# A change to a kernel

A Trainium2 kernel in raw Bass. Each change is traced through the code before it is run; then its result is given, and at the end why.

## The inputs

From the reference program:

~~~python
kernel_name = 'mk_pixart_seq_d2_seqx_r8_5bef21'
~~~

The reference program's inputs, by name, type and shape:

~~~text
x: float32 [4, 512, 128]
cond_1024: float32 [4, 128]
ctx_768: float32 [4, 32, 96]
L0_xcond_ln1_w: float32 [128]
L0_xcond_ln1_b: float32 [128]
L0_xcond_g1_w: float32 [128, 128]
L0_xcond_g1_b: float32 [128]
L0_xcond_b1_w: float32 [128, 128]
L0_xcond_b1_b: float32 [128]
L0_xcond_ln2_w: float32 [128]
L0_xcond_ln2_b: float32 [128]
L0_xcond_g2_w: float32 [128, 128]
L0_xcond_g2_b: float32 [128]
L0_xcond_b2_w: float32 [128, 128]
L0_xcond_b2_b: float32 [128]
L0_xcond_sa_wq: float32 [128, 1024]
L0_xcond_sa_wkv: float32 [128, 2048]
L0_xcond_sa_wo: float32 [1024, 128]
L0_xcond_sa_bo: float32 [128]
L0_xcond_ca_lnc_w: float32 [96]
L0_xcond_ca_lnc_b: float32 [96]
L0_xcond_ca_wq: float32 [128, 1024]
L0_xcond_ca_wkv: float32 [96, 2048]
L0_xcond_ca_wo: float32 [1024, 128]
L0_xcond_ca_bo: float32 [128]
L0_xcond_ff_w1: float32 [128, 512]
L0_xcond_ff_b1: float32 [512]
L0_xcond_ff_w2: float32 [512, 128]
L0_xcond_ff_b2: float32 [128]
L1_xcond_n1_w: float32 [128, 256]
L1_xcond_n1_b: float32 [256]
L1_xcond_n2_w: float32 [128, 256]
L1_xcond_n2_b: float32 [256]
L1_xcond_n3_w: float32 [128, 256]
L1_xcond_n3_b: float32 [256]
L1_xcond_q1: float32 [128, 1024]
L1_xcond_k1: float32 [128, 1024]
L1_xcond_v1: float32 [128, 1024]
L1_xcond_o1_w: float32 [1024, 128]
L1_xcond_o1_b: float32 [128]
L1_xcond_q2: float32 [128, 1024]
L1_xcond_k2: float32 [96, 1024]
L1_xcond_v2: float32 [96, 1024]
L1_xcond_o2_w: float32 [1024, 128]
L1_xcond_o2_b: float32 [128]
L1_xcond_ff_w1: float32 [128, 1024]
L1_xcond_ff_b1: float32 [1024]
L1_xcond_ff_w2: float32 [512, 128]
L1_xcond_ff_b2: float32 [128]
~~~

## The kernel

This version passes the check below. Parts that the changes do not touch are left out, as marked.

~~~python
from contextlib import ExitStack
import numpy as np
import concourse.bass as bass
from concourse import mybir
F32 = mybir.dt.float32
F32R = mybir.dt.float32r
ALU = mybir.AluOpType
ACT = mybir.ActivationFunctionType
AX_X = mybir.AxisListType.X
B, N, D = 4, 512, 128
H, DH = 16, 64
J, CD = 32, 96
P = 128
QT = N // P
KT = N // P
MID = H * DH
PAIRS = H // 2
FC = 4
TILES = 2 * QT
# ... lines 20 to 22 left out
S_BANKS = 2
P_SLOTS = 12
# ... lines 25 to 29 left out
KEEP = [("wo", PAIRS * D), ("f2", FC * D)]
CTXW = [("ck", MID), ("cv", MID)]
N_COLS = (8 + FC, 6 + 2 * FC)
N_ROWS = (3 * D + 2 * CD, 3 * D)
def spans(parts):
    out, at = {}, 0
    for name, n in parts:
# ... lines 37 to 42 stand in the diff
    return variant != "last", variant != "first"
def make_plan(rope, variant):
    own, prev = shape(variant)
# ... lines 46 to 107 stand in the diff
        return EVACUATE[step[2]]
    return "av"[step[1] % 2]
SIGNALS = {
    "pj_full": lambda s: s[0] in ("turn", "v", "q", "k", "r", "cq", "gate", "up"),
    "acc_full": lambda s: (s[0] == "out" and s[1] == QT - 1) or (s[0] == "cout" and s[1] == QT - 1)
    or (s[0] == "fout" and s[1] == FC - 1),
    "chain": lambda s: CHAIN * (s[0] == "norm"),
    "xn_made": lambda s: s[0] == "norm",
    "h_full": lambda s: s[0] == "turn",
    "h_hi_made": lambda s: s[0] == "turn",
    "h_lo_made": lambda s: s[0] == "turn",
    "v_act": lambda s: s[0] == "v" and s[1] % 2 == 0,
    "v_dve": lambda s: s[0] == "v" and s[1] % 2 == 1,
    "shuffled": lambda s: s[0] == "rot_cq",
# ... lines 122 to 129 stand in the diff
    "t_full": lambda s: s[0] in ("t", "ct"),
    "pt_act": lambda s: s[0] in ("t_copy", "ct_copy") and evacuator(s) == "a",
    "pt_dve": lambda s: s[0] in ("t_copy", "ct_copy") and evacuator(s) == "v",
    "recip_made": lambda s: s[0] == "recip",
    "r_in_made": lambda s: s[0] == "recip",
    "r_made": lambda s: s[0] == "r",
    "av_done": lambda s: s[0] == "av",
# ... lines 137 to 141 left out
    "c_max": lambda s: s[0] == "cs",
    "c_sub": lambda s: s[0] == "cs",
    "c_exp": lambda s: s[0] == "cexp",
    "c_summed": lambda s: s[0] == "csum",
    "c_inv": lambda s: s[0] == "csum",
    "c_norm": lambda s: s[0] == "csum",
# ... lines 148 to 158 stand in the diff
            first, full = (sum(int(count(s)) for s in plans[v]) for v in ("first", "full"))
            self.per_pass[name] = (first, full)
    def before(self, name):
        first, full = self.per_pass[name]
        if self.variant == "first":
# ... lines 164 to 181 stand in the diff
    with ExitStack() as top:
        def sb(name, shape, dt=F32, stack=top):
            return stack.enter_context(nc.sbuf_tensor(name, shape, dt))
        ident = sb("ident", [P, P])
        arena = sb("arena", [P, 20, N])
        probs = arena[:, 0:P_SLOTS, :]
        probsT = arena[:, P_SLOTS:P_SLOTS + 8, :]
# ... lines 189 to 197 left out
        k_hi = sb("k_hi", [P, 2, 2, N], F32R)
        k_lo = sb("k_lo", [P, 2, 2, N], F32R)
# ... lines 200 to 206 left out
        c_probs = sb("c_probs", [P, 2, N])
        c_probsT = sb("c_probsT", [P, 2, N])
# ... lines 209 to 226 left out
        def bank(name):
            return top.enter_context(nc.psum_tensor(name, [P, N], F32))
        s_bank = [bank(f"s_bank{i}") for i in range(S_BANKS)]
        acc_bank = bank("acc_bank")
        t_bank = [bank(f"t_bank{i}") for i in range(2)]
        pj_bank = [bank(f"pj_bank{i}") for i in range(2)]
        o_bank = bank("o_bank")
        for li in range(2):
            with ExitStack() as lay:
# ... lines 236 to 241 left out
                f2 = lsb("f2", [P, FC, D])
                cols = lsb("cols", [P, N_COLS[li]])
# ... lines 244 to 251 left out
                    env["rot_b"] = lsb("rot_b", [P, 2, N])
                    env["cqT"] = lsb("cqT", [P, 2, N])
# ... lines 254 to 256 left out
                    env["cqT"] = lsb("cqT", [P, 4, N])
# ... lines 258 to 279 left out
def setup(nc, li, rope, e, ctx_in, cond_in, tables, w128, w96, colp, rowp):
    raw, ident, v_sb, oT, condT = e["raw"], e["ident"], e["v_sb"], e["oT"], e["condT"]
    w_hi, w_lo, wo, f2, cols, bias_rows = e["w_hi"], e["w_lo"], e["wo"], e["f2"], e["cols"], e["bias_rows"]
    vecs, vw = e["vecs"], e["vw"]
    s_bank, t_bank, pj_bank, o_bank = e["s_bank"], e["t_bank"], e["pj_bank"], e["o_bank"]
    acc_bank = e["acc_bank"]
# ... lines 286 to 292 left out
        elif name in setup_at:
# ... lines 294 to 309 left out
    with ExitStack() as st:
# ... lines 311 to 326 left out
        def _(sp):
# ... lines 328 to 333 left out
            sp.dma_start(cols[:, :], colp).then_inc(small_in, 16)
# ... lines 335 to 338 left out
            sp.dma_start(wo[:, :, :].rearrange("p c d -> p (c d)"), w128[:, a:a + PAIRS * D]).then_inc(keep_in, 16)
# ... lines 340 to 358 left out
        def _(act):
# ... lines 360 to 384 left out
            if not rope:
                act.wait_ge(kw_full, 1)
                for i, bk in enumerate((s_bank[0], s_bank[1], acc_bank, o_bank)):
# ... lines 388 to 392 left out
                    ins.then_inc(kw_hi_made, 1)
        @block.vector
        def _(dve):
# ... lines 396 to 401 left out
            if rope:
# ... lines 403 to 408 left out
                dve.tensor_scalar(ctx_n, ctx_sb, e["mv"][:, 0, 0:1], e["rstd"][:, 0:1],
                                  ALU.subtract, ALU.mult).then_inc(ctx_step, 1)
# ... lines 411 to 432 left out
            else:
                for n in range(3):
                    dve.tensor_scalar(vecs[:, :, 2 * n], A[:, 8 * n:8 * n + B], cols[:, 2 * n:2 * n + 1], 1.0,
                                      ALU.add, ALU.add).then_inc(ada_step, 1)
                    dve.tensor_scalar(vecs[:, :, 2 * n + 1], A[:, 8 * n + 4:8 * n + 4 + B],
                                      cols[:, 2 * n + 1:2 * n + 2], None, ALU.add).then_inc(ada_step, 1)
            if rope:
                dve.wait_ge(kT_full, 1)
                cos, sin = (e["rope_cs"][:, i, 0:J].unsqueeze(1).broadcast_to([P, 4 * B, J]) for i in range(2))
                for i in range(2):
# ... lines 443 to 445 left out
                    dve.stream_shuffle(kT2[:, 4 * i:4 * i + 4, :].rearrange("p c n -> p (c n)"),
                                       pj_bank[i][:, :], SWAP).then_inc(kT_step, 1)
# ... lines 448 to 455 left out
            for i, (n, _) in enumerate(SPLIT[li]):
                dve.wait_ge(hi_made, i + 1)
                dve.tensor_tensor(w_lo[n][:, :], part(n), w_hi[n][:, :].bitcast(F32), ALU.subtract).then_inc(lo_made, 1)
            if not rope:
                for i, bk in enumerate((s_bank[0], s_bank[1], acc_bank, o_bank)):
# ... lines 461 to 467 left out
                    ins.then_inc(kw_lo_made, 1)
        @block.tensor
        def _(pe):
# ... lines 471 to 483 left out
            ins.then_inc(ada_full, 1)
# ... lines 485 to 487 left out
            for c in range(PAIRS):
                ins = pe.matmul(s_bank[c // 4][:, (c % 4) * P:(c % 4 + 1) * P], cv[0:CD, c * P:(c + 1) * P],
                                ctxT[0:CD, :], start=True, stop=True)
            ins.then_inc(vT_full, 1)
            for c in range(PAIRS):
                ins = pe.matmul(pj_bank[c // 4][:, (c % 4) * P:(c % 4 + 1) * P], ck[0:CD, c * P:(c + 1) * P],
                                ctxT[0:CD, :], start=True, stop=True)
            ins.then_inc(kT_full, 1)
            if not rope:
                cq = part("cq")
                for c in range(PAIRS):
                    ins = pe.transpose(t_bank[c // 4][:, (c % 4) * P:(c % 4 + 1) * P], cq[:, c * P:(c + 1) * P],
                                       ident[:, :])
                ins.then_inc(wqT_full, 1)
# ... lines 502 to 507 left out
            for odd in range(2):
                r = slice(DH * odd, DH * odd + DH)
                for c in range(PAIRS):
                    bk = (t_bank if odd else pj_bank)[c // 4]
                    ins = pe.matmul(bk[:, (c % 4) * P:(c % 4 + 1) * P], vcT[r, c, :], co[r, c, :],
                                    start=True, stop=True)
            ins.then_inc(vw_full, 1)
            if not rope:
                pe.wait_ge(ada_step, 6)
                for odd in range(2):
                    r = slice(DH * odd, DH * odd + DH)
                    for c in range(PAIRS):
                        bk = (s_bank[0], s_bank[1], acc_bank, o_bank)[2 * odd + c // 4]
                        ins = pe.matmul(bk[:, (c % 4) * P:(c % 4 + 1) * P], wqT[r, c, :], kT[r, c, :],
                                        start=True, stop=True)
                ins.then_inc(kw_full, 1)
def batch_loop(nc, li, rope, e, src, dst):
    ident, v_sb, oT, probs, probsT = e["ident"], e["v_sb"], e["oT"], e["probs"], e["probsT"]
    h_f, xn, h_hi, h_lo = e["h_f"], e["xn"], e["h_hi"], e["h_lo"]
    h2_f, xn2, h2_hi, h2_lo = e["h2_f"], e["xn2"], e["h2_hi"], e["h2_lo"]
    q_hi, q_lo, k_hi, k_lo = e["q_hi"], e["q_lo"], e["k_hi"], e["k_lo"]
# ... lines 529 to 533 left out
    cols, bias_rows, cqT, c_probs, c_probsT = e["cols"], e["bias_rows"], e["cqT"], e["c_probs"], e["c_probsT"]
    w_hi, w_lo, wo, f2 = e["w_hi"], e["w_lo"], e["wo"], e["f2"]
    s_bank, t_bank, pj_bank = e["s_bank"], e["t_bank"], e["pj_bank"]
    o_bank, acc_bank = e["o_bank"], e["acc_bank"]
    plans = {v: make_plan(rope, v) for v in ("first", "full", "last")}
    with ExitStack() as st:
        def sem(name):
            return st.enter_context(nc.semaphore(f"l{li}_{name}"))
        S = {name: sem(name) for name in SIGNALS}
        x_loaded, x_new_free = sem("x_loaded"), sem("x_new_free")
        def passes(eng, run):
            run(Pass(plans, "first", 0))
            with eng.Fori(1, B) as b:
# ... lines 547 to 568 stand in the diff
        block = st.enter_context(nc.Block())
        @block.sync
        def _(sp):
            rows = "b (t p) d -> b p t d"
            flat = "b p t d -> (b p) t d"
            sp.sem_inc(x_new_free, 16)
            sp.dma_start(x_sb[:, :, :], src.rearrange(rows, p=P)[0]).then_inc(x_loaded, 16)
            sp.wait_ge(S["bias0_made"], 1)
            sp.dma_start(x_sb[:, :, :], src.rearrange(rows, p=P)[1]).then_inc(x_loaded, 16)
# ... lines 578 to 584 left out
            for b in (B - 2, B - 1):
                sp.wait_ge(S["added"], 3 * b + 3)
                sp.dma_start(dst.rearrange(rows, p=P)[b], x_new[:, :, :]).then_inc(x_new_free, 16)
            sp.wait_ge(x_new_free, 16 * (B + 1))
        @block.gpsimd
        def _(pool):
            def bias(w, n):
                pool.wait_ge(S["xn_made"], w.at("xn_made", "norm", n))
                if n == 0 and w.prev:
                    pool.wait_ge(S["added"], w.at("added", "res", 0))
                x, out, made = (x_sb, x_res, "bias0_made") if n == 0 else (x_new, x_new, "biased")
                pool.tensor_tensor(out[:, :, :], x[:, :, :], bias_rows[:, n, :].unsqueeze(1).broadcast_to([P, QT, D]),
# ... lines 597 to 609 stand in the diff
                pool.tensor_tensor(r_in[:, :, :, :].rearrange("p t h d -> p h t d"),
                                   recips[:, :].rearrange("p (h t) -> p h t", h=2).unsqueeze(3).broadcast_to(shape4),
                                   e["ones"][:, 0:1].unsqueeze(2).unsqueeze(3).broadcast_to(shape4),
                                   ALU.mult).then_inc(S["r_in_made"], 1)
            def cross_norm(w, u):
                pool.wait_ge(S["c_inv"], w.at("c_inv", "csum", u))
                p4 = c_probs[:, u % 2, :].rearrange("p (h k) -> p h k", k=J)
# ... lines 617 to 631 left out
        def _(pe):
            def claim(w, *step):
                old = w.ring(PJ_KINDS, step)[1]
# ... lines 635 to 641 left out
            def turn_norm(w, n):
                pe.wait_ge(S["xn_made"], w.at("xn_made", "norm", n))
                claim(w, "turn", n)
                x = xn if n == 0 else xn2
                for t in range(QT):
                    ins = pe.transpose(pj(w, "turn", n)[:, t * P:(t + 1) * P], x[:, t, :], ident[:, :])
                ins.then_inc(S["pj_full"], 1)
            def project(w, step, weight, chunk):
                norm = {"q": 0, "k": 0, "cq": 1, "f": 2}[weight]
                pe.wait_ge(S["h_lo_made"], w.at("h_lo_made", "turn", norm))
                claim(w, *step)
                cs = slice(chunk * P, chunk * P + P)
# ... lines 654 to 656 left out
            def values(w, j):
                half, kt = j // KT, j % KT
                pe.wait_ge(S["h_lo_made"], w.at("h_lo_made", "turn", 0))
                claim(w, "v", j)
                ts, cs = slice(kt * P, kt * P + P), slice(half * N, half * N + N)
                three(pj(w, "v", j)[:, :], h_hi[:, ts], h_lo[:, ts], w_hi["v"][:, cs], w_lo["v"][:, cs]
                      ).then_inc(S["pj_full"], 1)
            def recip_rows(w, p):
                pe.wait_ge(S["r_in_made"], w.at("r_in_made", "recip", p))
                claim(w, "r", p)
                for t in range(QT):
                    ins = pe.transpose(pj(w, "r", p)[:, t * P:(t + 1) * P],
                                       r_in[:, t, :, :].rearrange("p h d -> p (h d)"), ident[:, :])
                ins.then_inc(S["pj_full"], 1)
            def claim_s(w, *step):
                old = w.ring(("s", "cs"), step)[1]
                if old:
                    if old[0] == "s":
                        pe.wait_ge(S["exp_made"], w.at("exp_made", "exp", *old[1:]))
                    else:
# ... lines 677 to 684 stand in the diff
                      k_hi[:, c % 2, head, :], k_lo[:, c % 2, head, :]).then_inc(S["s_full"], 1)
            def claim_t(w, *step):
                old = w.ring(("t", "ct"), step)[1]
                if old:
                    name = "pt_act" if evacuator(old) == "a" else "pt_dve"
                    pe.wait_ge(S[name], w.at(name, *copied(old)))
# ... lines 691 to 700 stand in the diff
                                       probs[:, tile(p, head, t), kt * P:(kt + 1) * P], ident[:, :])
# ... lines 702 to 716 stand in the diff
                                    probsT[:, KT * head + k, :], start=(k == 0), stop=(k == KT - 1))
                ins.then_inc(S["av_done"], 1)
            def out_rows(w, t):
                if t == 0:
                    pe.wait_ge(S["o_made"], w.at("o_made", "o", -1))
                for g in range(PAIRS):
                    ins = pe.matmul(acc_bank[:, t * P:(t + 1) * P], oT[:, g, t * P:(t + 1) * P], wo[:, g, :],
                                    start=(g == 0), stop=(g == PAIRS - 1))
                if t == QT - 1:
                    ins.then_inc(S["acc_full"], 1)
            def cross_scores(w, u):
                claim_s(w, "cs", u)
                if rope:
                    pe.wait_ge(S["rope_add"], w.at("rope_add", "rot_cq", 2 * u + 1))
                    pe.wait_ge(S["diag_made"], w.at("diag_made", "load", 0))
                    for t in range(QT):
                        for j in range(2):
                            ins = pe.matmul(s_of(w, "cs", u)[:, t * P:(t + 1) * P], cqT[:, j, t * P:(t + 1) * P],
                                            e["k_diag"][:, 2 * u + j, :], start=(j == 0), stop=(j == 1))
                    ins.then_inc(S["s_full"], 1)
                else:
                    pe.wait_ge(S["h_lo_made"], w.at("h_lo_made", "turn", 1))
# ... lines 739 to 741 left out
                    three(s_of(w, "cs", u)[:, :], h2_hi[:, ts], h2_lo[:, ts], kwh, kwl).then_inc(S["s_full"], 1)
            def turn_cross(w, u):
                pe.wait_ge(S["c_norm"], w.at("c_norm", "csum", u))
                claim_t(w, "ct", u)
                for j in range(4):
                    ins = pe.transpose(t_of(w, "ct", u)[:, j * P:(j + 1) * P],
                                       c_probs[:, u % 2, j * P:(j + 1) * P], ident[:, :])
                ins.then_inc(S["t_full"], 1)
            def cross_out(w, u):
                if u == 0:
                    pe.wait_ge(S["added"], w.at("added", "res", 0))
                name = "pt_act" if evacuator(("ct", u)) == "a" else "pt_dve"
                pe.wait_ge(S[name], w.at(name, "ct_copy", u))
                for j in range(4):
                    t, g = (j, u) if rope else (u, j)
                    first, last = (u == 0 and j == 0, u == QT - 1) if rope else (j == 0, j == 3)
                    ins = pe.matmul(acc_bank[:, t * P:(t + 1) * P], c_probsT[:, u % 2, j * P:(j + 1) * P],
                                    vw[:, bass.ds(w.b - 1, 1), g, :].rearrange("p b d -> p (b d)"),
                                    start=first, stop=last, skip_group_check=rope)
                if u == QT - 1:
                    ins.then_inc(S["acc_full"], 1)
                else:
                    ins.then_inc(S["c_done"], 1)
            def ff_out(w, i):
                if i == 0:
                    pe.wait_ge(S["added"], w.at("added", "res", 1))
# ... lines 768 to 779 stand in the diff
                    if kind == "turn":
                        turn_norm(w, i)
                    elif kind == "v":
                        values(w, i)
                    elif kind in ("q", "k", "cq"):
# ... lines 785 to 808 left out
        def blocks_out(eng, w, step):
            made = (step[0][:-5],) + step[1:]
            eng.wait_ge(S["t_full"], w.at("t_full", *made))
            bank = t_of(w, *made)[:, :]
            if step[0] == "ct_copy":
                u = step[1]
                if u >= 2:
# ... lines 816 to 831 stand in the diff
            def norm_hi(w, n):
# ... lines 833 to 843 stand in the diff
                else:
                    act.wait_ge(S["pj_full"], w.at("pj_full", x, c))
                    full = pj(w, x, c)[:, :]
# ... lines 847 to 881 stand in the diff
            def run(w):
                for step in w.plan:
                    kind, i = step[0], step[1]
                    if kind == "turn":
# ... lines 886 to 893 stand in the diff
                        act.copy(*blocks_out(act, w, step)).then_inc(S["pt_act"], 1)
                    elif kind == "r":
                        act.wait_ge(S["pj_full"], w.at("pj_full", "r", i))
                        if w.has("o", i - 1):
                            act.wait_ge(S["o_made"], w.at("o_made", "o", i - 1))
                        act.copy(r_sb[:, :], pj(w, "r", i)[:, :]).then_inc(S["r_made"], 1)
                    elif kind == "cexp":
                        act.wait_ge(S["c_sub"], w.at("c_sub", "cs", i))
                        act.activation(c_probs[:, i % 2, :], c_probs[:, i % 2, :], ACT.Exp).then_inc(S["c_exp"], 1)
# ... lines 903 to 906 left out
        def _(dve):
            def norm(w, n):
# ... lines 909 to 911 left out
                else:
                    dve.wait_ge(S["added"], w.at("added", "res", n - 1))
# ... lines 914 to 916 left out
                for t in range(QT):
                    ins = dve.bn_aggr(mv[:, t, :], stats[:, t, :])
                ins.then_inc(S["chain"], 1)
                inverse_root(dve, mv[:, :, 1], var_eps[:, :], half_var[:, :], sq[:, :], rstd[:, :], S["chain"],
                             w.at("chain", "norm", n) - CHAIN + 1)
                for t in range(QT):
                    ins = dve.tensor_scalar(out[:, t, :], x[:, t, :], mv[:, t, 0:1], rstd[:, t:t + 1],
                                            ALU.subtract, ALU.mult)
                ins.then_inc(S["xn_made"], 1)
            def scale_shift(w, n):
                f, hi, lo = (h_f, h_hi, h_lo) if n == 0 else (h2_f, h2_hi, h2_lo)
                vec = vec_own[:, 0:2] if n == 0 else vec_prev[:, 2 * n - 2:2 * n]
                dve.wait_ge(S["pj_full"], w.at("pj_full", "turn", n))
                dve.tensor_scalar(f[:, :], pj(w, "turn", n)[:, :], vec[:, 0:1], vec[:, 1:2],
                                  ALU.mult, ALU.add).then_inc(S["h_full"], 1)
                dve.wait_ge(S["h_hi_made"], w.at("h_hi_made", "turn", n))
                dve.tensor_tensor(lo[:, :], f[:, :], hi[:, :].bitcast(F32), ALU.subtract).then_inc(S["h_lo_made"], 1)
            def rotate(w, step):
# ... lines 935 to 946 stand in the diff
                shuffle = dve.stream_shuffle(b2, bank[:, :], SWAP)
                if kind == "rot_cq":
                    shuffle.then_inc(S["shuffled"], 1)
                    dve.wait_ge(S["shuffled"], w.at("shuffled", *step))
# ... lines 951 to 983 stand in the diff
                if u >= 2:
                    dve.wait_ge(S["t_full"], w.at("t_full", "ct", u - 2))
                sv = s_of(w, "cs", u)[:, :].rearrange("p (h k) -> p h k", k=J)
                dve.tensor_reduce(c_negmax[:, u, :], sv, AX_X, ALU.max, negate=True).then_inc(S["c_max"], 1)
                dve.wait_ge(S["c_max"], w.at("c_max", "cs", u))
                dve.tensor_tensor(c_probs[:, u % 2, :].rearrange("p (h k) -> p h k", k=J), sv,
                                  c_negmax[:, u, :].unsqueeze(2).broadcast_to([P, H, J]), ALU.add
# ... lines 991 to 997 left out
            def add_residual(w, n):
                dve.wait_ge(S["acc_full"], w.before("acc_full") + n + 1)
                if n == 0:
                    dve.wait_ge(S["bias0_made"], w.before("bias0_made"))
                    dve.wait_ge(x_new_free, w.b * 16)
                else:
                    dve.wait_ge(S["biased"], w.at("biased", "bias", n))
# ... lines 1005 to 1007 left out
            def run(w):
# ... lines 1009 to 1012 left out
                for step in w.plan:
                    kind, i = step[0], step[1]
                    if kind == "norm":
                        norm(w, i)
                    elif kind == "turn":
                        scale_shift(w, i)
                    elif kind == "v" and i % 2 == 1:
# ... lines 1020 to 1027 stand in the diff
                        dve.tensor_reduce(negmax[:, n % NM:n % NM + 1], s_of(w, *step)[:, :], AX_X, ALU.max,
                                          negate=True).then_inc(S["max_made"], 1)
                    elif kind in ("t_copy", "ct_copy") and evacuator(step) == "v":
                        dve.tensor_copy(*blocks_out(dve, w, step)).then_inc(S["pt_dve"], 1)
                    elif kind == "recip":
# ... lines 1033 to 1043 left out
                    elif kind == "cs":
                        cross_max(w, i)
                    elif kind == "csum":
                        cross_sum(w, i)
# ... lines 1048 to 1057 stand in the diff
            passes(dve, run)
def rope_tables():
    inv = (1.0 / np.float32(10000.0) ** (np.arange(0, DH, 2, dtype=np.float32) / np.float32(DH))).astype(np.float32)
    ang = np.arange(N, dtype=np.float32)[None, :] * inv[:, None]
# ... lines 1062 to 1107 left out
~~~

## The check

Each version is built for the chip and then run in the instruction-level simulator with its race detector on. The run must end, and the outputs must be finite and agree with the reference within bounds. A version can fail by a data race, a semaphore race, a deadlock, NaN or inf, wrong values, a read of memory that it has not written, or a refusal by the build. The simulator fills memory that was never written with NaN and refuses most reads of bytes that still belong to an earlier tile.

## Change 1, to the kernel above

~~~diff
--- before.py
+++ after.py
@@ -37,6 +37,21 @@
         out[name] = (at, n)
         at += n
     return out, at
+START = -8
+PAIR_STEPS = TILES
+T_LAG = 5
+AV_LAG = 1.5
+PAIR_TIMES = {
+    "rope": {"q": -7.5, "rot_q": -6.9, "k": -6.5, "rot_k": -5.9, "hi_q": -3.7, "lo_q": -2.9,
+             "hi_k": (-2.7, -1.7), "lo_k": (-1.9, -0.9)},
+    "plain": {"q": -7.5, "hi_q": -6.8, "lo_q": -5.9, "k": -6.5, "hi_k": (-5.8, -5.7), "lo_k": (-4.9, -4.8)},
+    "rope first": {"q": -4.8, "rot_q": -4.2, "k": -3.8, "rot_k": -3.2, "hi_q": -1.8, "lo_q": -1.4,
+                   "hi_k": (-1, -0.9), "lo_k": (-0.8, -0.7)},
+    "plain first": {"q": -4.8, "hi_q": -4.5, "lo_q": -4.3, "k": -3.8, "hi_k": (-3, -2.9), "lo_k": (-2.8, -2.7)},
+}
+V_TIMES = (-0.6, 2.6, 3.6, 5.6, 11.6, 12.6, 13.6, 19.6)
+CQ_TIMES = (0.6, 1.6)
+SLOT_GROUP = [g % 3 for g in range(H - 1)] + [1]
 EVACUATE = "aaaaaaaa"
 CHAIN = 12
 def shape(variant):
@@ -46,62 +61,56 @@
     steps = []
     def add(t, *step):
         steps.append((t, len(steps), step))
+    for p in range(-3, PAIRS):
+        if not (own if p >= 0 else prev):
+            continue
+        t = PAIR_STEPS * p
+        pair = []
+        for s in range(TILES):
+            pair += [(s, "s", p, s), (s + 0.3, "exp", p, s)]
+        at = PAIR_TIMES["rope" if rope else "plain"]
+        early = PAIR_TIMES["rope first" if rope else "plain first"] if p == 0 else at
+        for name, when in early.items():
+            if name in ("hi_k", "lo_k"):
+                pair += [(when[head], name, p, head) for head in range(2)]
+            elif rope or not name.startswith("rot"):
+                pair += [(when, name, p)]
+        for i in range(TILES):
+            pair += [(T_LAG + i + 0.1, "t", p, i), (T_LAG + i + 0.2, "t_copy", p, i)]
+        for k in range(KT):
+            pair += [(T_LAG + KT + AV_LAG + k, "av", p, k)]
+        pair += [(TILES + 1, "recip", p), (T_LAG + 7, "r", p), (T_LAG + KT + AV_LAG + 3.5, "o", p)]
+        for when, *step in pair:
+            if START <= t + when < START + PAIR_STEPS * PAIRS:
+                add(t + when, *step)
     if own:
-        add(-16, "norm", 0)
-        add(-12.5, "turn", 0)
+        add(START + 0.01, "norm", 0)
+        add(START + 2.5, "turn", 0)
         for j in range(2 * KT):
-            add(-10 + j if j < KT else -3 + 0.7 * (j - KT), "v", j)
-        add(-6, "q", 0), add(-5.9, "k", 0)
-        if rope:
-            add(-5.5, "rot_q", 0), add(-5.2, "rot_k", 0)
-        add(-4.5, "split_q", 0), add(-4, "split_k", 0)
-        add(10, "bias", 0)
-        for c in range(PAIRS):
-            for s in range(TILES):
-                add(8 * c + s, "s", c, s), add(8 * c + s + 0.3, "exp", c, s)
-            if c + 1 < PAIRS:
-                t = 8 * c
-                add(t + 0.5, "q", c + 1), add(t + 1.5, "k", c + 1)
-                if rope:
-                    add(t + 1.6, "rot_q", c + 1), add(t + 2.6, "rot_k", c + 1)
-                add(t + (3.5 if rope else 1.7), "split_q", c + 1)
-                add(t + (4.5 if rope else 2.7), "split_k", c + 1)
+            add(V_TIMES[j], "v", j)
+        add(16, "bias", 0)
     if prev:
-        add(-15.5, "av", -2, KT - 1), add(-15.4, "o", -2)
         add(-3.9, "load", 0)
-    pairs = ([-1] if prev else []) + (list(range(PAIRS - 1)) if own else [])
-    for p in pairs:
-        t = -16 if p < 0 else 8 * p + 8
-        add(t + 1.1, "recip", p), add(t + 5.4, "r", p)
-        for i in range(TILES):
-            add(t + i + 0.1, "t", p, i), add(t + i + 0.2, "t_copy", p, i)
-            if i >= 5:
-                add(t + i + 0.4, "av", p, i - 5)
-        if p < PAIRS - 2:
-            t = -7.5 if p < 0 else t + 9.3
-            add(t, "av", p, KT - 1), add(t + 0.5, "o", p)
-    if prev:
         for t in range(QT):
-            add(2 * t + 1.2, "out", t)
-        add(8.3, "res", 0)
-        add(8.4, "norm", 1), add(13.2, "turn", 1), add(9, "bias", 1)
+            add(6.5 + t, "out", t)
+        add(10.8, "res", 0), add(10.9, "norm", 1), add(14.5, "turn", 1), add(11.5, "bias", 1)
         for u in range(QT):
-            t = 18.2 + 4 * u if rope else 15 + 3 * u
+            t = 15 + 4 * u if rope else 15.5 + 3 * u
             if rope:
                 for j in range(2):
-                    add(t + 0.6 + j, "cq", 2 * u + j), add(t + 1.7 + j, "rot_cq", 2 * u + j)
-                t += 4.5
+                    add(t + CQ_TIMES[j], "cq", 2 * u + j), add(t + CQ_TIMES[j] + 0.95, "rot_cq", 2 * u + j)
+                t += 5.2
             add(t, "cs", u), add(t + 1, "cexp", u), add(t + 2, "csum", u)
             add(t + 4, "ct", u), add(t + 4.4, "ct_copy", u), add(t + 6, "cout", u)
-        t = 41 if rope else 30.9
-        add(t, "res", 1), add(t + 0.1, "norm", 2), add(t + 4.5, "turn", 2), add(t + 0.7, "bias", 2)
+        t = 39 if rope else 32
+        add(t, "res", 1), add(t + 0.1, "norm", 2), add(t + 3.5, "turn", 2), add(t + 0.7, "bias", 2)
+        t = 45.35 if rope else 37.35
         for i in range(FC):
-            t = (47.2 + 4 * i) if rope else 35 + 8 * (i // 2) + 3.3 * (i % 2)
-            add(t + 0.6, "gate", i)
+            add(t + 0.01 * i, "gate", i)
             if not rope:
-                add(t + 1, "up", i)
-            add(t + 3.6, "fout", i)
-        add(t + 4.5, "res", 2)
+                add(t + 0.01 * i, "up", i)
+            add(t + 1 + i, "fout", i)
+        add(t + 5.5, "res", 2)
     return [step for _, _, step in sorted(steps)]
 def evacuator(step):
     if step[0].startswith("t"):
@@ -122,8 +131,8 @@
     "sin_mul": lambda s: s[0] in ("rot_q", "rot_k"),
     "rope_mul": lambda s: s[0].startswith("rot"),
     "rope_add": lambda s: s[0].startswith("rot"),
-    "qk_hi": lambda s: {"split_q": 1, "split_k": 2}.get(s[0], 0),
-    "qk_lo": lambda s: {"split_q": 1, "split_k": 2}.get(s[0], 0),
+    "qk_hi": lambda s: s[0] in ("hi_q", "hi_k"),
+    "qk_lo": lambda s: s[0] in ("lo_q", "lo_k"),
     "s_full": lambda s: s[0] in ("s", "cs"),
     "max_made": lambda s: s[0] == "s",
     "exp_made": lambda s: s[0] == "exp",
@@ -148,11 +157,10 @@
     "c_done": lambda s: s[0] == "cout" and s[1] < QT - 1,
     "gelu_made": lambda s: s[0] == "gate",
     "hid_made": lambda s: s[0] == "up",
-    "f_done": lambda s: s[0] == "fout" and s[1] < FC - 1,
 }
 class Pass:
     def __init__(self, plans, variant, b):
-        self.plan, self.b, self.variant = plans[variant], b, variant
+        self.plan, self.b, self.variant, self.plans = plans[variant], b, variant, plans
         self.own, self.prev = shape(variant)
         self.per_pass = {}
         for name, count in SIGNALS.items():
@@ -164,18 +172,26 @@
             return 0
         return (self.b - 1) * full + first
     def at(self, name, *step):
-        n = 0
-        for s in self.plan:
-            n += int(SIGNALS[name](s))
-            if s == step:
-                return self.before(name) + n
-        raise KeyError(step)
+        if step not in self.plan:
+            assert self.has(*step) and self.per_pass[name][0] > 0, step
+            return self.before(name)
+        n = sum(int(SIGNALS[name](s)) for s in self.plan[:self.plan.index(step) + 1])
+        return self.before(name) + n
     def has(self, *step):
-        return step in self.plan
+        return step in self.plan or (self.prev and step[1] < 0)
     def ring(self, kinds, step):
-        these = [s for s in self.plan if s[0] in kinds]
+        these, first, full = ([s for s in plan if s[0] in kinds]
+                              for plan in (self.plan, self.plans["first"], self.plans["full"]))
+        shift = (len(full) - len(first)) % 2 if self.variant == "first" else 0
         i = these.index(step)
-        return i, (these[i - 2] if i >= 2 else None)
+        buffer = (i + shift) % 2
+        if i >= 2:
+            return buffer, these[i - 2]
+        if not self.prev:
+            return buffer, None
+        assert first[-2:] == full[-2:]
+        old = full[-1] if (len(full) - 1) % 2 == buffer else full[-2]
+        return buffer, (old[0], old[1] - PAIRS) + old[2:]
 PJ_KINDS = ("turn", "v", "q", "k", "r", "cq", "gate", "up")
 ROTATIONS = ("rot_q", "rot_k", "rot_cq")
 def build(nc, x_in, x_mid, x_out, ctx_in, cond_in, tables, w128, w96, colp, rowp):
@@ -547,22 +563,26 @@
                 run(Pass(plans, "full", b))
             run(Pass(plans, "last", B))
         def pj(w, *step):
-            return pj_bank[w.ring(PJ_KINDS, step)[0] % 2]
+            return pj_bank[w.ring(PJ_KINDS, step)[0]]
         def t_of(w, *step):
-            return t_bank[w.ring(("t", "ct"), step)[0] % 2]
+            return t_bank[w.ring(("t", "ct"), step)[0]]
         def s_of(w, *step):
-            return s_bank[w.ring(("s", "cs"), step)[0] % 2]
+            return s_bank[w.ring(("s", "cs"), step)[0]]
         def tile(p, head, qt):
-            return (p % PAIRS * TILES + head * QT + qt) % P_SLOTS
+            return SLOT_GROUP[2 * (p % PAIRS) + head] * QT + qt
         def copied(step):
             return (step[0] + "_copy",) + step[1:]
         def rotated(step):
             kind, c = step
             return cqT[:, c % 2, :] if kind == "rot_cq" else e["rot_a"][:, kind == "rot_k", :]
+        def hidden(i):
+            return (cqT, c_probs)[i // 2][:, i % 2, :] if rope else cqT[:, i, :]
         def reader(w, step):
             kind, i = step
             if kind in ("q", "k"):
-                return (("rope_mul", "rot_" + kind, i) if rope else ("qk_lo", "split_" + kind, i))
+                if rope:
+                    return "rope_mul", "rot_" + kind, i
+                return ("qk_lo", "lo_q", i) if kind == "q" else ("qk_lo", "lo_k", i, 1)
             return {"turn": ("h_full", "turn", i), "v": ("v_dve" if i % 2 else "v_act", "v", i),
                     "r": ("r_made", "r", i), "cq": ("rope_mul", "rot_cq", i),
                     "gate": ("gelu_made", "gate", i), "up": ("hid_made", "up", i)}[kind]
@@ -597,13 +617,13 @@
                                    ALU.add).then_inc(S[made], 1)
             def rope_sum(w, step):
                 pool.wait_ge(S["rope_mul"], w.at("rope_mul", *step))
-                out, swapped = rotated(step), e["rot_b"][:, w.ring(ROTATIONS, step)[0] % 2, :]
+                out, swapped = rotated(step), e["rot_b"][:, w.ring(ROTATIONS, step)[0], :]
                 if step[0] != "rot_cq":
                     pool.tensor_tensor(swapped, swapped, e["rope_cs"][:, 1, :], ALU.mult).then_inc(S["sin_mul"], 1)
                     pool.wait_ge(S["sin_mul"], w.at("sin_mul", *step))
                 pool.tensor_tensor(out, out, swapped, ALU.add).then_inc(S["rope_add"], 1)
             def spread(w, p):
-                if p >= 0 and w.has("r", p - 1):
+                if w.has("r", p - 1):
                     pool.wait_ge(S["pj_full"], w.at("pj_full", "r", p - 1))
                 pool.wait_ge(S["recip_made"], w.at("recip_made", "recip", p))
                 shape4 = [P, 2, QT, DH]
@@ -677,8 +697,8 @@
                         pe.wait_ge(S["c_sub"], w.at("c_sub", *old))
             def scores(w, c, s):
                 head, qt = s // QT, s % QT
-                if s == 0:
-                    pe.wait_ge(S["qk_lo"], w.at("qk_lo", "split_k", c))
+                if qt == 0:
+                    pe.wait_ge(S["qk_lo"], w.at("qk_lo", "lo_k", c, head))
                 claim_s(w, "s", c, s)
                 ts = slice(qt * P, qt * P + P)
                 three(s_of(w, "s", c, s)[:, :], q_hi[:, c % 2, ts], q_lo[:, c % 2, ts],
@@ -691,10 +711,7 @@
             def turn_probs(w, p, i):
                 head, kt = i // KT, i % KT
                 if kt == 0:
-                    if p < 0:
-                        pe.wait_ge(S["exp_made"], w.before("exp_made"))
-                    else:
-                        pe.wait_ge(S["exp_made"], w.at("exp_made", "exp", p, head * QT + QT - 1))
+                    pe.wait_ge(S["exp_made"], w.at("exp_made", "exp", p, head * QT + QT - 1))
                 claim_t(w, "t", p, i)
                 for t in range(QT):
                     ins = pe.transpose(t_of(w, "t", p, i)[:, t * P:(t + 1) * P],
@@ -702,15 +719,16 @@
                 ins.then_inc(S["t_full"], 1)
             def weigh(w, p, k):
                 if k == 0:
-                    if p == 0:
-                        pe.wait_ge(S["v_act"], w.at("v_act", "v", 2 * KT - 2))
-                        pe.wait_ge(S["v_dve"], w.at("v_dve", "v", 2 * KT - 1))
+                    if p in (0, PAIRS // 2):
+                        last = KT * (1 + 2 * p // PAIRS) - 1
+                        pe.wait_ge(S["v_act"], w.at("v_act", "v", last - 1))
+                        pe.wait_ge(S["v_dve"], w.at("v_dve", "v", last))
                     if w.has("o", p - 1):
                         pe.wait_ge(S["o_made"], w.at("o_made", "o", p - 1))
                 for name, engine in (("pt_act", "a"), ("pt_dve", "v")):
                     mine = [i for i in (k, KT + k) if EVACUATE[i] == engine]
                     if mine:
-                        pe.wait_ge(S[name], w.before(name) if p == -2 else w.at(name, "t_copy", p, mine[-1]))
+                        pe.wait_ge(S[name], w.at(name, "t_copy", p, mine[-1]))
                 for head in range(2):
                     h = 2 * (p % PAIRS) + head
                     ins = pe.matmul(o_bank[DH * head:DH * head + DH, :], v_sb[:, k, h * DH:(h + 1) * DH],
@@ -768,12 +786,10 @@
                 pe.wait_ge(S["gelu_made" if rope else "hid_made"],
                            w.at("gelu_made", "gate", i) if rope else w.at("hid_made", "up", i))
                 for t in range(QT):
-                    ins = pe.matmul(acc_bank[:, t * P:(t + 1) * P], cqT[:, i % 2, t * P:(t + 1) * P], f2[:, i, :],
+                    ins = pe.matmul(acc_bank[:, t * P:(t + 1) * P], hidden(i)[:, t * P:(t + 1) * P], f2[:, i, :],
                                     start=(i == 0 and t == 0), stop=(i == FC - 1), skip_group_check=True)
                 if i == FC - 1:
                     ins.then_inc(S["acc_full"], 1)
-                else:
-                    ins.then_inc(S["f_done"], 1)
             def run(w):
                 for step in w.plan:
                     kind, i = step[0], step[1]
@@ -816,16 +832,14 @@
                     eng.wait_ge(S["c_done"], w.at("c_done", "cout", u - 2))
                 return c_probsT[:, u % 2, :], bank
             p, i = step[1], step[2]
-            if p == -1 and i % KT < KT - 1:
-                eng.wait_ge(S["av_done"], w.before("av_done"))
-            elif w.has("av", p - 1, i % KT):
+            if w.has("av", p - 1, i % KT):
                 eng.wait_ge(S["av_done"], w.at("av_done", "av", p - 1, i % KT))
             return probsT[:, i, :], bank
         def value_slot(eng, w, j):
             eng.wait_ge(S["pj_full"], w.at("pj_full", "v", j))
             if w.prev:
-                half1 = j >= KT
-                eng.wait_ge(S["av_done"], w.at("av_done", "av", -1, KT - 1) if half1 else w.before("av_done"))
+                last_pair = (j // KT + 1) * PAIRS // 2 - 1 - PAIRS
+                eng.wait_ge(S["av_done"], w.at("av_done", "av", last_pair, KT - 1))
             return v_sb[:, j % KT, j // KT * N:(j // KT + 1) * N]
         @block.scalar
         def _(act):
@@ -833,11 +847,11 @@
                 f, hi = (h_f, h_hi) if n == 0 else (h2_f, h2_hi)
                 act.wait_ge(S["h_full"], w.at("h_full", "turn", n))
                 act.copy(hi[:, :], f[:, :]).then_inc(S["h_hi_made"], 1)
-            def high(w, x, c):
-                if c >= 2:
+            def high(w, step):
+                kind, c = step[:2]
+                x = kind[-1]
+                if w.has("s", c - 2, TILES - 1):
                     act.wait_ge(S["s_full"], w.at("s_full", "s", c - 2, TILES - 1))
-                elif w.prev:
-                    act.wait_ge(S["s_full"], w.before("s_full"))
                 if rope:
                     act.wait_ge(S["rope_add"], w.at("rope_add", f"rot_{x}", c))
                     full = rotated((f"rot_{x}", c))
@@ -847,35 +861,25 @@
                 if x == "q":
                     act.mul(q_hi[:, c % 2, :], full, SCALE).then_inc(S["qk_hi"], 1)
                 else:
-                    for head in range(2):
-                        r = slice(DH * head, DH * head + DH)
-                        act.copy(k_hi[r, c % 2, head, :], full[r, :]).then_inc(S["qk_hi"], 1)
+                    head = step[2]
+                    rows = slice(DH * head, DH * head + DH)
+                    act.copy(k_hi[rows, c % 2, head, :], full[rows, :]).then_inc(S["qk_hi"], 1)
             def exps(w, c, s):
-                n = c * TILES + s
-                if n >= P_SLOTS:
-                    old = n - P_SLOTS
-                    act.wait_ge(S["t_full"], w.at("t_full", "t", old // TILES, old % TILES // QT * KT + KT - 1))
-                elif n == 0 and w.prev:
-                    act.wait_ge(S["t_full"], w.at("t_full", "t", -1, TILES - 1))
-                if s == 0:
-                    if w.has("recip", c - 2):
-                        act.wait_ge(S["recip_made"], w.at("recip_made", "recip", c - 2))
-                    elif w.prev:
-                        act.wait_ge(S["recip_made"], w.before("recip_made"))
+                n, head, qt = c * TILES + s, s // QT, s % QT
+                if qt == 0:
+                    old = next(g for g in range(2 * c + head - 1, -PAIRS * 4, -1)
+                               if SLOT_GROUP[g % H] == SLOT_GROUP[(2 * c + head) % H])
+                    if w.has("t", old // 2, old % 2 * KT + KT - 1):
+                        act.wait_ge(S["t_full"], w.at("t_full", "t", old // 2, old % 2 * KT + KT - 1))
+                if s == 0 and w.has("recip", c - 2):
+                    act.wait_ge(S["recip_made"], w.at("recip_made", "recip", c - 2))
                 act.wait_ge(S["max_made"], w.at("max_made", "s", c, s))
-                act.activation(probs[:, n % P_SLOTS, :], s_of(w, "s", c, s)[:, :], ACT.Exp,
+                act.activation(probs[:, tile(c, head, qt), :], s_of(w, "s", c, s)[:, :], ACT.Exp,
                                bias=negmax[:, n % NM:n % NM + 1],
                                accum_out=sums[:, c % 2, s:s + 1]).then_inc(S["exp_made"], 1)
             def gelu(w, i):
                 act.wait_ge(S["pj_full"], w.at("pj_full", "gate", i))
-                if rope:
-                    if i < 2:
-                        act.wait_ge(S["s_full"], w.at("s_full", "cs", QT - 1))
-                    else:
-                        act.wait_ge(S["f_done"], w.at("f_done", "fout", i - 2))
-                elif i >= 2:
-                    act.wait_ge(S["hid_made"], w.at("hid_made", "up", i - 2))
-                out = cqT[:, i % 2, :] if rope else cqT[:, 2 + i % 2, :]
+                out = hidden(i) if rope else (c_probs, c_probsT)[i // 2][:, i % 2, :]
                 col = 8 + i if rope else 6 + FC + i
                 act.activation(out, pj(w, "gate", i)[:, :], ACT.Gelu, bias=cols[:, col:col + 1]
                                ).then_inc(S["gelu_made"], 1)
@@ -886,8 +890,8 @@
                         norm_hi(w, i)
                     elif kind == "v" and i % 2 == 0:
                         act.copy(value_slot(act, w, i), pj(w, "v", i)[:, :]).then_inc(S["v_act"], 1)
-                    elif kind in ("split_q", "split_k"):
-                        high(w, kind[-1], i)
+                    elif kind in ("hi_q", "hi_k"):
+                        high(w, step)
                     elif kind == "exp":
                         exps(w, i, step[2])
                     elif kind in ("t_copy", "ct_copy") and evacuator(step) == "a":
@@ -935,12 +939,10 @@
                 kind, c = step
                 j, old = w.ring(ROTATIONS, step)
                 name = kind[4:]
-                a, b2, bank = rotated(step), e["rot_b"][:, j % 2, :], pj(w, name, c)
+                a, b2, bank = rotated(step), e["rot_b"][:, j, :], pj(w, name, c)
                 dve.wait_ge(S["pj_full"], w.at("pj_full", name, c))
                 if old:
                     dve.wait_ge(S["rope_add"], w.at("rope_add", *old))
-                elif w.prev:
-                    dve.wait_ge(S["rope_add"], w.before("rope_add"))
                 if kind == "rot_cq" and c >= 2:
                     dve.wait_ge(S["s_full"], w.at("s_full", "cs", c // 2 - 1))
                 dve.tensor_tensor(a, bank[:, :], e["rope_cs"][:, 0, :], ALU.mult)
@@ -951,33 +953,29 @@
                     dve.tensor_tensor(b2, b2, e["rope_cs"][:, 1, :], ALU.mult).then_inc(S["rope_mul"], 1)
                 else:
                     shuffle.then_inc(S["rope_mul"], 1)
-            def low(w, x, c):
-                dve.wait_ge(S["qk_hi"], w.at("qk_hi", f"split_{x}", c))
-                if rope:
-                    full = rotated((f"rot_{x}", c))
-                else:
-                    full = pj(w, x, c)[:, :]
+            def low(w, step):
+                kind, c = step[:2]
+                x = kind[-1]
+                dve.wait_ge(S["qk_hi"], w.at("qk_hi", "hi_" + x, *step[1:]))
+                full = rotated((f"rot_{x}", c)) if rope else pj(w, x, c)[:, :]
                 if x == "q":
                     dve.scalar_tensor_tensor(out=q_lo[:, c % 2, :], in0=full, scalar=SCALE,
                                              in1=q_hi[:, c % 2, :].bitcast(F32), op0=ALU.mult, op1=ALU.subtract
                                              ).then_inc(S["qk_lo"], 1)
                 else:
-                    for head in range(2):
-                        r = slice(DH * head, DH * head + DH)
-                        dve.tensor_tensor(k_lo[r, c % 2, head, :], full[r, :], k_hi[r, c % 2, head, :].bitcast(F32),
-                                          ALU.subtract).then_inc(S["qk_lo"], 1)
+                    head = step[2]
+                    rows = slice(DH * head, DH * head + DH)
+                    dve.tensor_tensor(k_lo[rows, c % 2, head, :], full[rows, :],
+                                      k_hi[rows, c % 2, head, :].bitcast(F32), ALU.subtract
+                                      ).then_inc(S["qk_lo"], 1)
             def invert(w, p):
-                if p < 0:
-                    dve.wait_ge(S["exp_made"], w.before("exp_made"))
-                    dve.wait_ge(S["r_in_made"], w.before("r_in_made"))
-                else:
-                    dve.wait_ge(S["exp_made"], w.at("exp_made", "exp", p, TILES - 1))
-                    if w.has("recip", p - 1):
-                        dve.wait_ge(S["r_in_made"], w.at("r_in_made", "recip", p - 1))
+                dve.wait_ge(S["exp_made"], w.at("exp_made", "exp", p, TILES - 1))
+                if w.has("recip", p - 1):
+                    dve.wait_ge(S["r_in_made"], w.at("r_in_made", "recip", p - 1))
                 dve.reciprocal(recips[:, :], sums[:, p % 2, :]).then_inc(S["recip_made"], 1)
             def divide(w, p):
                 dve.wait_ge(S["av_done"], w.at("av_done", "av", p, KT - 1))
-                dve.wait_ge(S["r_made"], w.before("r_made") if p == -2 else w.at("r_made", "r", p))
+                dve.wait_ge(S["r_made"], w.at("r_made", "r", p))
                 dve.tensor_tensor(oT[:, p % PAIRS, :], o_bank[:, :], r_sb[:, :], ALU.mult).then_inc(S["o_made"], 1)
             def cross_max(w, u):
                 dve.wait_ge(S["s_full"], w.at("s_full", "cs", u))
@@ -1020,8 +1018,8 @@
                         dve.tensor_copy(value_slot(dve, w, i), pj(w, "v", i)[:, :]).then_inc(S["v_dve"], 1)
                     elif kind.startswith("rot") and rope:
                         rotate(w, step)
-                    elif kind in ("split_q", "split_k"):
-                        low(w, kind[-1], i)
+                    elif kind in ("lo_q", "lo_k"):
+                        low(w, step)
                     elif kind == "s":
                         n = i * TILES + step[2]
                         dve.wait_ge(S["s_full"], w.at("s_full", *step))
@@ -1048,10 +1046,9 @@
                     elif kind == "up":
                         dve.wait_ge(S["pj_full"], w.at("pj_full", "up", i))
                         dve.wait_ge(S["gelu_made"], w.at("gelu_made", "gate", i))
-                        if i >= 2:
-                            dve.wait_ge(S["f_done"], w.at("f_done", "fout", i - 2))
-                        dve.scalar_tensor_tensor(out=cqT[:, i % 2, :], in0=pj(w, "up", i)[:, :],
-                                                 scalar=cols[:, 6 + i:7 + i], in1=cqT[:, 2 + i % 2, :],
+                        dve.scalar_tensor_tensor(out=hidden(i), in0=pj(w, "up", i)[:, :],
+                                                 scalar=cols[:, 6 + i:7 + i],
+                                                 in1=(c_probs, c_probsT)[i // 2][:, i % 2, :],
                                                  op0=ALU.add, op1=ALU.mult).then_inc(S["hid_made"], 1)
                     elif kind == "res":
                         add_residual(w, i)
~~~

### Trace

1. The hunks, in order.
- Constants: `PAIR_TIMES`, `V_TIMES`, `CQ_TIMES`, `SLOT_GROUP`.
- `make_plan`: each pair's steps are cut to the window [-8, 56), so part of a pair runs in the next pass as p = -1 or -2.
- `SIGNALS`: `qk_hi` and `qk_lo` count single steps; `f_done` is gone.
- `Pass.at/has/ring`: steps of the earlier pass, and buffer parity.
- `tile`: slots of `probs`. `hidden`: `cqT`, `c_probs`. `reader`: new step names.
- `spread`, `scores`, `turn_probs`, `weigh`, `blocks_out`, `value_slot`: waits; `ff_out`: the operand, and its `f_done` increment is gone.
- `high`, `exps`, `gelu`, `rotate`, `low`, `invert`, `divide`, `up`: waits and operands.

2. Window. Pair 7 has t=56, so its `s` steps (56 and up) drop out, while p=-1 has t=-8 and `s` at -8..-1. Its `q`, `k`, `hi`, `lo` (48.5..55.1) stay in the old pass. For pair 6, t=48: `t` i=0..2 fall at 53.1..55.1. As p=-2, i=3 falls at -7.9. `recip` 6 is at 57, or -7 as p=-2. `av` 5 ends at 53.5 and `o` 5 at 54. Each step appears in exactly one pass, so none is lost or doubled.

3. `at` for a step not in the plan returns `before(name)`, the whole earlier total. Used for `lo_k,-1,head` (done at 54.1 and 55.1), `s,-2,7` (done at 55), `av,-3`, `recip,-3`, `r,-3`, `o,-3`: all belong to earlier passes. The assertion needs a nonzero first-pass count. `qk_lo`, `s_full`, `av_done`, `recip_made`, `r_made` and `o_made` all have one. `pt_dve` has none in the first pass, but the old `t` steps go by `pt_act`, because `EVACUATE` is all "a".

4. Parity in `ring`. The full pass uses i%2; the first pass adds the length difference, so its last step ends on full's last buffer. If full has odd length, the next pass's first step uses buffer 0, and `full[-1]` is chosen as old; even length picks `full[-2]`. The assertion compares tails: pj ends k 7 (49.5), r 5 (52); t ends with pair 6, i=1,2; s ends with (6,6),(6,7); rotations end with rot_q 7, rot_k 7. They are equal in both.

5. Probs slots. Groups are 0,1,2 repeating, but g=15 takes 1, the same as g=13. Does exp of pair 7 head 1 overwrite live rows? For c=-1, head=1, the search passes -2 (group 2) and finds -3, so it waits for `t,-2,7` at -3.9, before exp at -3.7. For c=0, head 0: old=-4, `t,-2,3` at -7.9. For c=0, head 1: old=-1, `t,-1,7` at 4.1, exp at 4.3. For c=1, head 0: old=-2, `t,-1,3` at 0.1. Middle c=4, head 0: old g=5, `t,2,7` at 28.1, exp 32.3. Ordered and no cycle.

6. probsT, o_bank, r_sb. `t_copy p,i` waits for `av p-1,i%4`: at most 8p+5.5 against 8p+8.2 for i=3. `av p,0` at 8p+10.5 follows `t_copy p,4` at 8p+9.2 and `o p-1` at 8p+6. `r` copying waits for `o p-1`. `out` starts at 6.5 after `o,-1` at 6; `o,0` at 14 rewrites oT only after `av 0,3`, which PE issues after the `out` matmuls. TensorE matmuls complete in program order by the Trainium skill's TensorE page.

7. Values. Half 0 (v0..3, -0.6..5.6) waits for pair -5, thus `before`. Half 1 (v4.., 11.6) waits for `av,-1,3` at 5.5. `weigh` at p=0 needs v2, v3; at p=4, last=4*(1+1)-1=7, so v6, v7 at 19.6. Each half is made before its first read.

8. pj ring, possible deadlock. Rope start: turn0 -5.5, q0 -4.8, r(-2) -4, k0 -3.8; k0 needs rot_q at -4.2. Then v0 -0.6, q1 0.5, k1 1.5, v1 2.6 needs rot_q1 at 1.1. Middle: cq0 15.6, q3 16.5, cq1 16.6 needs rot_cq0 at 16.55; k3 17.5 needs rot_q3 at 17.1. Then v7 and cq2 at 19.6, r1 20, cq3 20.6 needs rot_cq2 at 20.55. Plain: q1 0.5, k1 1.5, v1 2.6 needs lo_q at 2.1; v2 3.6 needs lo_k at 3.2. Last group: gate i and up i follow each other and claim the step two places back, whose reader is earlier in plan. All waits point backward.

9. High and low. `hi_q,1` at 4.3 waits for `s,-1,7` at -1; pair 0 uses `before`. Single-buffered `rot_a`: rot_q at 1.1 follows lo_q at -1.4; ACT's read is covered by DVE's `qk_hi` wait. `scores` waits for `lo_k,c,head` at qt=0: -1.9 and -0.9 before s 0 and s 4.

10. The old `low` waited for both K heads. Now plain `lo_k,c,0` waits only for `hi_k,c,0`, so DVE may read pj_bank rows 0-63 while ACT reads rows 64-127. Does that collide? The Trainium skill's PSUM page makes the collision unit bank × 32-partition quadrant and reports different quadrants clean. Rows 0-63 are quadrants 0,1 and 64-127 are 2,3: disjoint. The bank is reclaimed only after `lo_k,c,1`, the last reader.

11. Removed gelu and `f_done` waits. Four hidden chunks now have distinct slots: rope cqT[0,1], c_probs[0,1]; plain cqT 0..3 of its four. Could gelu overwrite what cross attention reads? `pj_full` of gate comes after cs, ct and cout on in-order PE, so those reads are over. Plain parks gelu in c_probs and c_probsT; `up` waits for `gelu_made`. In the next pass cross_max runs after `s_full` of cs, past fout on PE. ct_copy's `t_full` chains back through c_norm and c_inv to DVE, past `up`.

12. acc_bank: fout/res 2 (rope 50.85) precede `o,-1` on DVE, which gates `out`. res 0 10.8 precedes cout 26.2; last cout 38.2 precedes res 1 39 and fout 46.35. Plain: 30.5, 32, 38.35. c_probs reuse at cs 2 (plain 21.5) waits for ct 0 at 19.5.

13. negmax uses n%NM with n=-8..-1; the value of NM is left out. A write of n follows `s_full`, which implies older exps are read. Only an odd modulus would alias n=55 with -8, and nothing shown suggests it.

14. Weighing. No fault found. The riskiest new accesses are g=15's early slot reuse, closed by the `t_full` wait on `t,-2,7`, and the split K reads, closed by disjoint quadrants. The remaining doubt is in unseen constants and the large reordering. The forecast is that the version passes.

Verdict before the run: it passes the check (chance of passing: 79 in 100).

### Result

The version passed the check.

## Why change 1 passed

A near version deadlocked:

~~~text
DeadlockException: Deadlock detected!
simulate(): machine quiescent with 16 timeline(s) still parked — deadlock:
  Core 0: PE waits for ACT, ACT waits for PE.
  The program has branches, so an instruction said to be still to come may never run.
  Core 0: PE is stuck at I-818 (EventSemaphore, just before kernel.py:733): l0_v_act (Sem139) is 2 and must be >= 4. ACT I-3350 
~~~

From that version to this one:

~~~diff
--- before.py
+++ after.py
@@ -720,7 +720,8 @@
             def weigh(w, p, k):
                 if k == 0:
-                    if p == 0:
-                        pe.wait_ge(S["v_act"], w.at("v_act", "v", 2 * KT - 2))
-                        pe.wait_ge(S["v_dve"], w.at("v_dve", "v", 2 * KT - 1))
+                    if p in (0, PAIRS // 2):
+                        last = KT * (1 + 2 * p // PAIRS) - 1
+                        pe.wait_ge(S["v_act"], w.at("v_act", "v", last - 1))
+                        pe.wait_ge(S["v_dve"], w.at("v_dve", "v", last))
                     if w.has("o", p - 1):
                         pe.wait_ge(S["o_made"], w.at("o_made", "o", p - 1))
~~~

The new plan makes values in two halves: `V_TIMES` puts v0 to v3 at -0.6, 2.6, 3.6 and 5.6, and v4 to v7 at 11.6, 12.6, 13.6 and 19.6. The first `av 0,0` stands at 5 + 4 + 1.5 = 10.5.

With the old `if p == 0` wait, PE stops at 10.5 for v6 and v7. PE itself must still issue the projections of v4 to v7, and `value_slot` holds each copy until `pj_full`. That is a cycle. The message matches: `l0_v_act` is 2 (v0 and v2 in the first pass) and must be at least 4 (v6), with PE and ACT waiting for each other.

This version waits by half, with `last = KT * (1 + 2 * p // PAIRS) - 1`. At p=0, last is 3, so v2 (3.6) and v3 (5.6) are asked for before 10.5. At p=4, last is 7, so v6 (13.6) and v7 (19.6) are asked for before 32 + 10.5 = 42.5. The shorter wait is enough for the data: pairs 0 to 3 read heads 0 to 7, columns 0 to 511, which are half 0. Pairs 4 to 7 come after the p=4 wait in PE's order.

The rule comes from the code: an engine must not wait for a result that needs its own later instruction. The near version's run bears it out.

On a chip. No chip run of this version is shown, and a pass in the simulator leaves that open.

The trace in hindsight. The forecast was right. Step 7 decided it, with step 6's "`av p,0` at 8p+10.5". It named v2 and v3 for p=0 and recounted `last` as 7 for p=4, but never set v3 at 5.6 against 10.5, or v7 against 42.5, so the deadlock side stayed open. Its "v6, v7 at 19.6" holds for v7; v6 is at 13.6. Step 8's "All waits point backward" was tested for the pj ring, not for `weigh`. Step 14 named slot reuse and the split K reads as riskiest; the run that broke was at the value wait. Step 13 rests on NM, which is left out. The pass settles, in the simulator, the doubt over unseen constants and the reordering.

To carry over. When a schedule moves producers later in an engine's own program, compare each wait's target position with the waiting instruction's position, and check that the wait asks only for the part the reader uses.
